# Regrouping the dense tiles into runs of sixteen: pair bases computed in setup, shifted tile keys, and the matching range checks and schedule constants

A Trainium2 kernel in raw Bass, reviewed for correctness before it was run.

## The reference

~~~python
import numpy as np
import jax
import jax.numpy as jnp
def _softmax(x, axis=-1):
    return jax.nn.softmax(x, axis=axis)
def _gelu(x):
    return jax.nn.gelu(x, approximate=True)
def _silu(x):
    return jax.nn.silu(x)
def _sigmoid(x):
    return jax.nn.sigmoid(x)
def _layernorm(x, axis=-1, eps=1e-05):
    m = jnp.mean(x, axis=axis, keepdims=True)
    v = jnp.var(x, axis=axis, keepdims=True)
    return (x - m) / jnp.sqrt(v + eps)
def _scatter_add(tgt, idx, src, axis=0):
    return tgt.at[idx].add(src)
def _segment_sum(src, seg, n):
    return jax.ops.segment_sum(src, seg, n)
kernel_name = 'mk_gnn_resnorm_d2_gnn_r16_9d10c2'
def setup_inputs(seed: int=0):
    np.random.seed(seed)
    _w = jnp.asarray
    def _rec_inputs():
        import jax
        import jax.numpy as jnp
        _gk = jax.random.key(seed)
        x = -0.0002117 + 1 * jax.random.normal(jax.random.fold_in(_gk, 1), (6250, 256), jnp.float32)
        _s = jax.random.randint(jax.random.fold_in(_gk, 2), (50000,), 0, 6250, jnp.int32)
        _d = jax.random.randint(jax.random.fold_in(_gk, 3), (50000,), 0, 6250, jnp.int32)
        _loop = jnp.arange(6250, dtype=jnp.int32)
        src = jnp.concatenate([_s, _d, _loop])
        dst = jnp.concatenate([_d, _s, _loop])
        _o = jnp.argsort(dst, stable=True)
        src = src[_o]
        dst = dst[_o]
        return (x, src, dst)
    x, src, dst = _rec_inputs()
    def _L0_gnn_setup():
        import jax, jax.numpy as jnp
        import numpy as np
        N_NODES = 6250
        N_EDGES = 20000
        D_IN, D_HID, D_OUT = (256, 1024, 256)
        BN_EPS = 1e-05
        key = jax.random.key(seed)
        ks = jax.random.split(key, 6)
        x = jax.random.normal(ks[0], (N_NODES, D_IN), dtype=jnp.float32)
        edge_index = jax.random.randint(ks[1], (2, N_EDGES), 0, N_NODES, dtype=jnp.int64)
        W1 = jax.random.normal(ks[2], (D_IN, D_HID), dtype=jnp.float32) * (1.0 / np.sqrt(D_IN))
        b1 = jnp.zeros((D_HID,), dtype=jnp.float32)
        gamma = jnp.ones((D_HID,), dtype=jnp.float32)
        beta = jnp.zeros((D_HID,), dtype=jnp.float32)
        W2 = jax.random.normal(ks[3], (D_HID, D_OUT), dtype=jnp.float32) * (1.0 / np.sqrt(D_HID))
        b2 = jnp.zeros((D_OUT,), dtype=jnp.float32)
        return {'x': x, 'edge_index': edge_index, 'W1': W1, 'b1': b1, 'gamma': gamma, 'beta': beta, 'W2': W2, 'b2': b2}
    _L0_gnn_all = _L0_gnn_setup()
    _L0_gnn_in = {k: v for k, v in _L0_gnn_all.items() if k in ('W1', 'b1', 'gamma', 'beta', 'W2', 'b2')}
    del _L0_gnn_all
    def _L1_gnn_setup():
        import jax, jax.numpy as jnp
        import numpy as np
        N, E, D, H = (625, 20000, 256, 256)
        key = jax.random.key(seed)
        ks = jax.random.split(key, 8)
        s = 1.0 / np.sqrt(D)
        return {'x': jax.random.normal(ks[0], (N, D), jnp.float32), 'edge_index': jax.random.randint(ks[1], (2, E), 0, N, dtype=jnp.int32), 'W1': jax.random.normal(ks[2], (H, D), jnp.float32) * s, 'b1': jnp.zeros((H,), jnp.float32), 'W2': jax.random.normal(ks[3], (H, H), jnp.float32) * s, 'b2': jnp.zeros((H,), jnp.float32), 'W3': jax.random.normal(ks[4], (H, H), jnp.float32) * s, 'b3': jnp.zeros((H,), jnp.float32)}
    _L1_gnn_all = _L1_gnn_setup()
    _L1_gnn_in = {k: v for k, v in _L1_gnn_all.items() if k in ('W1', 'b1', 'W2', 'b2', 'W3', 'b3')}
    del _L1_gnn_all
    return {'x': x, 'src': src, 'dst': dst, 'L0_gnn_W1': _L0_gnn_in['W1'], 'L0_gnn_b1': _L0_gnn_in['b1'], 'L0_gnn_gamma': _L0_gnn_in['gamma'], 'L0_gnn_beta': _L0_gnn_in['beta'], 'L0_gnn_W2': _L0_gnn_in['W2'], 'L0_gnn_b2': _L0_gnn_in['b2'], 'L1_gnn_W1': _L1_gnn_in['W1'], 'L1_gnn_b1': _L1_gnn_in['b1'], 'L1_gnn_W2': _L1_gnn_in['W2'], 'L1_gnn_b2': _L1_gnn_in['b2'], 'L1_gnn_W3': _L1_gnn_in['W3'], 'L1_gnn_b3': _L1_gnn_in['b3']}
def reference(x, src, dst, L0_gnn_W1, L0_gnn_b1, L0_gnn_gamma, L0_gnn_beta, L0_gnn_W2, L0_gnn_b2, L1_gnn_W1, L1_gnn_b1, L1_gnn_W2, L1_gnn_b2, L1_gnn_W3, L1_gnn_b3):
    import jax
    import jax.numpy as jnp
    def _L0_gnn_ref(x, edge_index, W1, b1, gamma, beta, W2, b2):
        import jax, jax.numpy as jnp
        import numpy as np
        N_NODES = 6250
        N_EDGES = 20000
        D_IN, D_HID, D_OUT = (256, 1024, 256)
        BN_EPS = 1e-05
        src, dst = (edge_index[0], edge_index[1])
        agg = jax.ops.segment_sum(x[src], dst, num_segments=x.shape[0])
        h = agg + x
        h1 = h @ W1 + b1
        mean = jnp.mean(h1, axis=0)
        var = jnp.mean(jnp.square(h1 - mean), axis=0)
        h1 = (h1 - mean) * jax.lax.rsqrt(var + BN_EPS) * gamma + beta
        h1 = jax.nn.relu(h1)
        out = jax.nn.relu(h1 @ W2 + b2)
        return out
    def _L1_gnn_ref(x, edge_index, W1, b1, W2, b2, W3, b3):
        import jax, jax.numpy as jnp
        import numpy as np
        N, E, D, H = (625, 20000, 256, 256)
        n = x.shape[0]
        loop = jnp.arange(n, dtype=edge_index.dtype)
        src = jnp.concatenate([edge_index[0], loop])
        dst = jnp.concatenate([edge_index[1], loop])
        deg = jax.ops.segment_sum(jnp.ones_like(dst, jnp.float32), dst, num_segments=n)
        dinv = jnp.where(deg > 0, jax.lax.rsqrt(deg), 0.0)
        norm = dinv[src] * dinv[dst]
        def layer(h, W, b):
            h = h @ W.T
            msg = h[src] * norm[:, None]
            agg = jax.ops.segment_sum(msg, dst, num_segments=n)
            return jax.nn.relu(agg + b)
        h = layer(x, W1, b1)
        h = layer(h, W2, b2)
        h = layer(h, W3, b3)
        return h
    edge_index = jnp.stack([src, dst])
    x = _layernorm(x + _L0_gnn_ref(x, edge_index, L0_gnn_W1, L0_gnn_b1, L0_gnn_gamma, L0_gnn_beta, L0_gnn_W2, L0_gnn_b2), axis=-1)
    x = _layernorm(x + _L1_gnn_ref(x, edge_index, L1_gnn_W1, L1_gnn_b1, L1_gnn_W2, L1_gnn_b2, L1_gnn_W3, L1_gnn_b3), axis=-1)
    return x
_drawn_inputs = setup_inputs
def setup_inputs(seed=0):
    import zlib
    import numpy as np
    out = dict(_drawn_inputs(seed))
    spreads = {'L0_gnn_b1': (0.0, 0.8),
     'L0_gnn_gamma': (1.0, 0.2),
     'L0_gnn_beta': (0.0, 0.1),
     'L0_gnn_b2': (0.0, 0.1),
     'L1_gnn_b1': (0.0, 0.314),
     'L1_gnn_b2': (0.0, 0.1),
     'L1_gnn_b3': (0.0, 0.1)}
    factors = {}
    for name, (base, spread) in spreads.items():
        noise = np.random.default_rng([zlib.crc32(name.encode()), seed]).standard_normal(out[name].shape)
        drawn = base * np.exp(spread * noise) if base else spread * noise
        out[name] = jnp.asarray(drawn.astype(out[name].dtype))
    for name, factor in factors.items():
        out[name] = (out[name] * factor).astype(out[name].dtype)
    return out
~~~

## The kernel before

This version passed the check below.

Parts that the change does not touch are left out, as marked.

~~~python
import itertools
from contextlib import ExitStack
import concourse.bass as bass
from concourse import mybir
F32 = mybir.dt.float32
BF16 = mybir.dt.bfloat16
F32R = mybir.dt.float32r
FP16 = mybir.dt.float16
I32 = mybir.dt.int32
U8 = mybir.dt.uint8
U16 = mybir.dt.uint16
U32 = mybir.dt.uint32
ALU = mybir.AluOpType
ACT = mybir.ActivationFunctionType
AX_X = mybir.AxisListType.X
P = 128
TILES = 8
SLOTS = 4
WIN = 128
CHUNK = 256
PAD_DST = 8192
EPS = 1e-5
MARGIN = 55
DENSE = ((0, 15), (29, 44), (58, 73), (84, 92))
HALF = 91
SUPER = 15
SPAN = 12
TALLY = 96
NARROW = 32
STRIPS = 4
HALVES = TILES // STRIPS
BLOCKS = 7
PAIRS = 4
HALVED = 2
UPPER = -4096
FRONT = 4
HALFRUNS = 4
QUAD = 4
SLOTS0 = 3
def gnn_kernel(nc, x, src, dst, w1, b1, gamma, beta, w2, b2, wl, bl, out):
    N, D = x.shape
    E = src.shape[0]
    HID = w1.shape[1]
    DH, HT = D // P, HID // P
    HP = HT // 2
    GE = TILES * P
    NG = -(-E // GE)
    TAIL = E - (NG - 1) * GE
    NWIN = -(-N // WIN)
    NCOL = max(N, NWIN * WIN) + WIN
    NB = -(-N // P)
    NCH = N // CHUNK
    REM = N - NCH * CHUNK
    BPC = CHUNK // P
    REMB = N - (NB - 1) * P
    HB = 8
    NHB = (NB - 1) // HB
    NROW = NHB + 1
    assert NG <= P and 0 < REM <= P and D == 2 * P and HT % 2 == 0 and NCH % 2 == 0
    assert N < PAD_DST - WIN and NB == NROW * BLOCKS and NB - 1 == NHB * HB
    ND = len(DENSE)
    DG = [g1 - g0 for g0, g1 in DENSE]
    DT = [n * TILES - (TILES // 2 if g1 - 1 == HALF else 0) for n, (g0, g1) in zip(DG, DENSE)]
    NSG = [-(-n // SUPER) for n in DT]
    G0, T0, S0 = ([sum(n[:d]) for d in range(ND + 1)] for n in (DG, DT, NSG))
    NT, NS, MSG = T0[ND], S0[ND], max(NSG)
    STEP = ND * NB
    assert all(g1 < NG for g0, g1 in DENSE) and 4 < NSG[0] and MSG <= 8
    SPARSE = [k for k in range(NG) if k == HALF or not any(g0 <= k < g1 for g0, g1 in DENSE)]
    NSP = len(SPARSE)
    NTP = G0[ND] * TILES
    assert NTP - NT == TILES // 2 and DENSE[-1][1] - 1 == HALF
    EVERY = list(range(NG))
    DLOADS = NB // BLOCKS
    ENDS = [9, 22, 35, NSP - 8]
    BEGUN = [0, 7, 14, 14]
    CLOSING = {i: 1 for i in range(NSP - 6, NSP - 1)}
    LATER = range(1, 4)
    STEPS_AT = {a: [[] for _ in range(NSP)] for a in LATER}
    BETWEEN = {a: [] for a in LATER}
    for a in LATER:
        for d in range(ND):
            g0, b0 = (ENDS[d - 1] + 1, 0) if d else (0, BEGUN[a])
            for b in range(b0, NB):
                STEPS_AT[a][g0 + (b - b0) * (ENDS[d] + 1 - g0) // (NB - b0)].append((a, d, b))
        early = [i for i in CLOSING for _ in range(CLOSING[i])] if a > 1 else []
        for b in range(BEGUN[a]):
# ... lines 88 to 91 left out
    def retire_plan(added, pairs):
        last = max(added)
        per = E / N
        ready = []
        for c in range(NCH + 1):
            lo, hi = c * CHUNK - MARGIN, (c + 1) * CHUNK + MARGIN
            ready.append((max(added[k] for k in range(NG) if k * GE < hi * per and (k + 1) * GE > lo * per), c))
        ready.sort()
        at, when = [[] for _ in range(last + 1)], 0
        for t, c in ready:
            when = max(t, when)
            when = min(when + (len(at[when]) > (when >= pairs)), last)
            at[when].append(c)
        return at
    def bounds(added, at):
        when = {c: t for t, cs in enumerate(at) for c in cs}
        least, most = [], []
        for k in range(NG):
            here = min(int((k + 0.5) * GE * N / E) // CHUNK, NCH)
            gone = [c for c in when if when[c] < added[k]]
            least.append(max([CHUNK * (c + 1) for c in gone if c < here], default=0))
            most.append(min([CHUNK * c for c in gone if c > here], default=PAD_DST))
            assert here not in gone
        return least, most
    RUNS0 = [divmod(j, 2) for j in range(HALFRUNS)]
    FIRST0 = [S0[d] + QUAD * q for d, q in RUNS0]
    assert all(NSG[d] == 2 * QUAD for d, q in RUNS0) and FIRST0 == list(range(0, QUAD * HALFRUNS, QUAD))
    TILES0 = QUAD * SUPER * HALFRUNS
    DGROUPS = [k for g0, g1 in DENSE for k in range(g0, g1)]
    LIGHT = DGROUPS[:TILES0 // TILES]
    HALFS = (DGROUPS[TILES0 // TILES] if TILES0 % TILES else None, HALF, HALF, HALF)
# ... lines 123 to 130 left out
    BEGIN = 2
    TURN = NS0 // 2 if HALFRUNS else BEGIN
    TILES_AT = [a + b for a, b in zip(spread(range(TILES0), BEGIN, TURN), spread(range(TILES0, NT), TURN, NS0 - 1))]
# ... lines 134 to 155 left out
    LEAST = [max(a, b) for a, b in zip(bound0[0], bound1[0])]
    MOST = [min(a, b) for a, b in zip(bound0[1], bound1[1])]
# ... lines 158 to 161 left out
    FIRST = [T0[d] + g * SUPER for d in range(ND) for g in range(NSG[d])]
    LAST = [T0[d] + min(DT[d], (g + 1) * SUPER) - 1 for d in range(ND) for g in range(NSG[d])]
    assert sum(TILES_AT, []) == list(range(NT))
    READ = 5
    PARTS_AT = [list(range(3 * s - 3, min(3 * s, NCH + 1))) if HALFRUNS and s else [] for s in range(NS0)]
    assert not HALFRUNS or (sum(PARTS_AT, []) == list(range(NCH + 1)) and not any(PARTS_AT[READY0 - 1:]))
    PLAN = []
    for s in range(NS0):
# ... lines 170 to 182 left out
        for n, m in enumerate(more):
            behind[(2 * n + 1) * len(work) // (2 * len(more))].append(m)
        PLAN.append([x for w, ms in zip(work, behind) for x in (w, *ms)])
    x1_d = nc.dram_tensor("x1_d", (N, D), F32).ap()
    tables = [nc.dram_tensor(f"table{i}_d", (N, D), F32).ap() for i in range(2)]
    parts = [nc.dram_tensor(f"parts{i}_d", (NB * P, HALVED * D), F32).ap() for i in range(2)]
    h_d = nc.dram_tensor("h_d", ((NCH + 1) * P, HT * CHUNK), F32).ap()
    NBP = NB + NB % 2
    ad_d = nc.dram_tensor("ad_d", (ND, P, MSG, NBP * P), U8).ap()
    assert (DLOADS - 1) * BLOCKS // 2 + PAIRS == NBP // 2 and BLOCKS < 2 * PAIRS
    src_d = nc.dram_tensor("src_d", (NG, GE), F32).ap()
    with ExitStack() as ctx:
        def sb(name, shape, dt=F32):
            return ctx.enter_context(nc.sbuf_tensor(name, shape, dt))
        def sem(name):
            return ctx.enter_context(nc.semaphore(name))
        ps = ctx.enter_context(nc.psum_tensor("ps", [P, 8, 512], F32))
        iota = sb("iota", [P, P])
        iotap = sb("iotap", [P, 1])
        ident = sb("ident", [P, P])
        ones = sb("ones", [P, 1])
        zeros = sb("zeros", [P, DH])
# ... lines 205 to 210 left out
        rel = sb("rel", [P, NG, TILES])
        dstt = sb("dstt", [P, NG, TILES], U16)
        lot = sb("lot", [P, G0[ND], TILES])
        keyt = sb("keyt", [P, G0[ND], TILES])
        ctl = sb("ctl", [1, NG], I32)
        offs = sb("offs", [1, NT], I32)
        bases = sb("bases", [1, NS], I32)
        early = sb("early", [1, 1], I32)
        least = sb("least", [1, 2, NG])
        LIMIT = (P - SPAN, SPAN - 1, -1, 0, TALLY - 1, 0, -1)
        LIMITS = len(LIMIT)
        limits = sb("limits", [1, LIMITS])
        worst = sb("worst", [1, 2 * LIMITS + 1])
        acc = sb("acc", [P, DH, NCOL])
        with nc.sbuf_tensor("ring", [P, SLOTS, TILES, D], F32) as ring:
            split0 = ring[:, SLOTS0, :, :].rearrange("p t d -> p (t d)").rearrange(
                "p (u b e d) -> p u b e d", u=2, b=BPC, e=HALVED)
        sb("ringlow", [P, SLOTS0, TILES, D])
        hbuf0 = sb("hbuf0", [P, QUAD, HALVED * D], F32R)
# ... lines 230 to 233 left out
        unread = sb("unread", [NG, GE], U8)
        tally = sb("tally", [NG, 2 + TALLY])
        shift = sb("shift", [P, NG, HALVES])
        deg = sb("deg", [NB, P])
# ... lines 238 to 245 left out
        with nc.sbuf_tensor("us", [P, 2, DH, CHUNK], F32) as us:
# ... lines 247 to 249 left out
        LEFT = WIN // 2
        TOOK = LEFT + 2 * WIN
        counted = turned[:, LEFT:TOOK]
        moved = turned[:, TOOK:TOOK + 2 * WIN]
        at = TOOK + 2 * WIN
        blockhot = turned[:, at:at + 1 + NB]
        shiftbits = turned[:, at + 1 + NB:at + 9 + NB]
        gmin_i = turned[:, at + 9 + NB:at + 10 + NB].bitcast(I32)
        assert TALLY <= WIN and at + 10 + NB <= 2 * DH * CHUNK
        lnst = sb("lnst", [P, BPC, 6])
        lnmv = sb("lnmv", [P, BPC, 2])
        lnstd = sb("lnstd", [P, BPC])
        lnrec = sb("lnrec", [P, BPC])
        gcol = sb("gcol", [NG, 4 + 4 * TILES])
        pcur = sb("pcur", [P, 1])
        relx = sb("relx", [P, TILES])
        u_at = [0]
        def part(region, n):
            u_at[0] += n
            return region[:, u_at[0] - n:u_at[0]]
        TB = 4
        JW = NBP // 2 * SPAN
        SETUP = 4 * GE + HALVES * P
        BUILD = max(SETUP, 2 * NBP * P // 4 + TB * (P // 2) + TB * (JW // 2))
        VCOLS = max(BUILD + P // 2 + JW // 2 + 2 * P + 3 * NTP, (2 * HALVED + 7) * BPC * D)
        vreg = sb("vreg", [P, VCOLS])
        u_at[0] = 0
        aclear = [part(vreg, NBP * P // 4) for _ in range(2)]
        ablk = [t.bitcast(U16).rearrange("p (b n) -> p b n", n=P) for t in aclear]
        lohot = part(vreg, TB * (P // 2)).bitcast(BF16).rearrange("p (s n) -> p s n", s=TB)
        jhot = part(vreg, TB * (JW // 2)).bitcast(BF16).rearrange("p (s n) -> p s n", s=TB)
        u_at[0] = BUILD
        iotal = part(vreg, P // 2).bitcast(FP16)
        iotaj = part(vreg, JW // 2).bitcast(FP16)
        rowt = part(vreg, 2 * P + 2 * NTP)[0:1, :]
        weight = part(vreg, NTP).rearrange("p (g t) -> p g t", t=TILES)
        u_at[0] = 0
        ts = part(vreg, 2 * BPC * D).rearrange("p (u b d) -> p u b d", u=2, b=BPC)
        x1s = part(vreg, 2 * BPC * D).rearrange("p (u b d) -> p u b d", u=2, b=BPC)
        split = part(vreg, 2 * BPC * HALVED * D).rearrange("p (u b e d) -> p u b e d", u=2, b=BPC, e=HALVED)
        ownrows = part(vreg, 2 * BPC * D).rearrange("p (u b d) -> p u b d", u=2, b=BPC)
        yt = part(vreg, BPC * D).rearrange("p (b d) -> p b d", b=BPC)
        assert u_at[0] <= VCOLS
        rel_f, lo_f, key_f, hi_f = (vreg[0:NG, i * GE:(i + 1) * GE] for i in range(4))
        mask_f = us[0:NG, :, :, :].rearrange("p s h n -> p (s h n)")
        DEGC = -(-NCOL // 8) * 8
        ACOLS = MSG * 2 * PAIRS * P // 4
        BCOLS = BLOCKS * HALVED * D
        KCOLS = DEGC + DH * HID + HT * (NCH + 1) * 6
        UCOLS = max(KCOLS + 2 * HT * CHUNK, 2 * ACOLS + BCOLS + 2 * MSG * P)
        u_at[0] = 0
        with nc.sbuf_tensor("ureg", [P, UCOLS], F32) as ureg:
            degrow = part(ureg, DEGC)
# ... lines 303 to 309 left out
        hbuf = sb("hbuf", [P, BLOCKS, HALVED * D], F32R)
        wide = sb("wide", [P, 2, MSG, P], F32R)
        assert ACOLS + BCOLS + 2 * MSG * P <= KCOLS
        abuf.append(sb("abuf1", [P, MSG, 2 * PAIRS * P], U8))
        sb("between", [P, KCOLS + HT * CHUNK - (2 * ACOLS + BCOLS + 2 * MSG * P)])
        quads = sb("quads", [P, 2, QUAD, 2 * PAIRS * P], U8)
        assert 2 * QUAD * 2 * PAIRS * P <= 4 * HT * CHUNK
        RAW = 3 * DH * D
        wraw = [acc[:, 1, NCOL - RAW + i * DH * D:NCOL - RAW + (i + 1) * DH * D].rearrange("p (h d) -> p h d", h=DH)
                for i in range(3)]
        shift_f = vreg[0:NG, 4 * GE:SETUP]
        flat = ring[:, :, :, :].rearrange("p s t d -> p (s t d)")
        hT = flat[:, 0:2 * HT * CHUNK].rearrange("p (b m n) -> p b m n", b=2, m=HT)
        w2_s = ring[:, SLOTS - 1, :, :]
        GS = TILES * D
# ... lines 325 to 402 left out
        SPOT, TURNS = END0 + 1, 19
        STATS_AT = list(range(NS0 - 2 - HT, NS0 - 2))
        WELL = len(sum(AT0[:STATS_AT[0]], []))
        EVEN, ODD = NCH // 2 + 1, NCH // 2
        STEPS = [9, 3, 3, 6]
        ADDED, NORMED = 2, 4
        STORES = [32, 16, 16, 16]
        WIDE = REM // 16 * 16
        slow_sems = retiring("x", True, True)
        slow = []
        for a in range(4):
            s = dict(slow_sems)
            before = max(a - 1, 0)
            s["zero"] = a * NCH1
            s["xzero"] = (a * EVEN, a * ODD)
# ... lines 418 to 426 left out
        for a in range(1, 4):
# ... lines 428 to 435 left out
            s["tbzero"] = tuple(16 * (a - 1) * n for n in (EVEN, ODD))
        assert ORDER1.index(NCH) >= NCH - 1
        block = ctx.enter_context(nc.Block())
        def blocks_stored(eng, n):
# ... lines 440 to 443 left out
            if not isinstance(n, int) or n > 0:
                eng.wait_ge(s, n)
        def order(eng, s, begun=0):
            n = [begun]
            def step(ins):
                n[0] += 1
                ins.then_inc(s, 1)
                eng.wait_ge(s, n[0])
            return step
        KEYS = 14
        def regular(eng):
            eng.wait_ge(s_key, KEYS)
            return eng.value_load(early[0:1, 0:1], min_val=0, max_val=1)
        def size(c):
            return REM if c == NCH else CHUNK
        def cols(c):
            return slice(c * CHUNK, c * CHUNK + size(c))
        def blocks(n):
            return [(b, min(P, n - b * P)) for b in range(-(-n // P))]
# ... lines 463 to 471 left out
        MORDER = ORDER0[:-3:-1] + sorted(ORDER0[:-2])
        MLOAD = 12
# ... lines 474 to 483 left out
        SOURCE = (x, tables[0], tables[1], tables[0])
        OWNBANK = (1, 0, 0, 0)
        BUILDBANK = 2
# ... lines 487 to 538 left out
        def _(sp):
# ... lines 540 to 546 left out
            for i, v in enumerate((b2, *bl)):
                sp.dma_start(bias_bc[:, i, :], v.rearrange("(a n) -> a n", a=1).to_broadcast([P, D])).then_inc(s_wts, 16)
            sp.wait_ge(s_edgef, 1)
            sp.dma_start(src_d[:, :], src_f).then_inc(s_srcst, 16)
# ... lines 551 to 575 left out
            if HALFRUNS:
                load_part(0)
                load_part(1)
            sp.wait_ge(s_key, KEYS)
            load_own(sp, 0, fast[0], 0, ORDER0[0])
            sp.wait_ge(s_bz, 1)
            for t in parts:
                sp.dma_start(t[N:NB * P, :], vreg[0:P - REMB, 0:HALVED * D]).then_inc(s_pad, 16)
            for work in PLAN:
                for what, n, pr in work:
# ... lines 586 to 686 left out
        def _(act):
# ... lines 688 to 717 left out
            def clear_block(g):
                wait(act, s_bst[g % 2], g // 2 * 16)
                act.copy(aclear[g % 2], zeros[:, 0:1].to_broadcast([P, NBP * P // 4])).then_inc(s_bz, 1)
            def widen0(k):
                m, bl = k // BLOCKS, k % BLOCKS
# ... lines 723 to 726 left out
            def general(a):
# ... lines 728 to 741 left out
                with act.Fori(0, NG) as k:
                    act.wait_ge(gx["gm"], (k + base) * NB + 1)
                    act.dma_start(srcx, src_d[bass.ds(k, 1), :].to_broadcast([P, GE])).then_inc(gx["src"], 16)
                    for m in range(NROW):
                        act.wait_ge(gx["gm"], (k + base) * NB + (m * HB + 1))
                        at = m * HB * P
                        if m < NHB:
# ... lines 749 to 821 left out
            def widen(k):
# ... lines 823 to 826 left out
                ns = NSG[k // NB % ND]
                act.copy(wide[:, k % 2, 0:ns, :], one_block(abuf[n % 2][:, 0:ns, :], n % DLOADS, bl)).then_inc(s_wide, 1)
                if bl == BLOCKS - 1 and n + 2 < 3 * ND * DLOADS:
                    load_block(n + 2)
# ... lines 831 to 861 left out
            for a in LATER:
# ... lines 863 to 868 left out
                r = 0
                for i in range(NSP):
                    keep_strips(a, i)
                    for step in STEPS_AT[a][i]:
# ... lines 873 to 885 left out
        def _(pe):
            for i, t in enumerate((src_f, rel_f, dst_f)):
                pe.wait_ge(s_edgef, 1 + (i > 0))
                for j in range(TILES):
                    ins = pe.transpose(ps[:, 2 * i + j // 4, (j % 4) * P:(j % 4) * P + NG],
                                       t[:, j * P:(j + 1) * P], ident[0:NG, 0:NG])
                    if j % 4 == 3:
                        ins.then_inc(s_ptr, 1)
            for u in range(HALVES):
                ins = pe.transpose(ps[:, 6, u * P:u * P + NG], shift_f[:, u * P:(u + 1) * P], ident[0:NG, 0:NG])
            ins.then_inc(s_ptr, 1)
            for i in range(2):
                ins = pe.matmul(ps[0:1, 7, i * P:i * P + NG], gcol[:, i:i + 1], ident[0:NG, 0:NG], start=True, stop=True)
            ins.then_inc(s_ptr, 1)
            pe.wait_ge(s_idx, 8)
            pe.wait_ge(s_wts, 16 * 11)
            for l in range(3):
                for ih in range(DH):
                    for oh in range(DH):
                        at = ih * D + oh * P
                        ins = pe.transpose(ps[:, 2 + l, at:at + P], wraw[l][:, oh, ih * P:(ih + 1) * P],
                                           ident[:, :])
                ins.then_inc(s_wtp, 1)
            pe.transpose(ps[:, 7, 0:3 * HT], bnrow[:, :], ident[0:3 * HT, 0:3 * HT]).then_inc(s_wtp, 1)
            pe.wait_ge(s_wtc, 4)
            def tile_keys():
                pe.wait_ge(s_key, 7)
                for i, t in enumerate((lo_f, key_f)):
                    for j in range(TILES):
                        pe.transpose(ps[:, 2 * i + j // 4, (j % 4) * P:(j % 4) * P + NG],
                                     t[:, j * P:(j + 1) * P], ident[0:NG, 0:NG])
                for i in range(2):
                    for d, (g0, g1) in enumerate(DENSE):
                        for j in range(TILES):
                            at = T0[d] + j * DG[d]
                            ins = pe.matmul(ps[0:1, 6 + i, at:at + DG[d]], gcol[:, 2 + i * TILES + j:3 + i * TILES + j],
                                            ident[0:NG, g0:g1], start=True, stop=True)
                ins.then_inc(s_kt, 1)
            def count(bank, one, hots):
# ... lines 925 to 935 left out
            def group_strips(a, i):
# ... lines 937 to 941 left out
                for u in used(a, i):
                    for j in range(STRIPS):
                        ins = pe.matmul(ps[j * NARROW:(j + 1) * NARROW, 4, u * D:(u + 1) * D],
                                        hot[:, n % 2, u * STRIPS + j, :], ring[:, i % slots, u * STRIPS + j, :],
                                        start=True, stop=True, tile_position=(0, j * NARROW))
                ins.then_inc(g["strip"], 1)
            def group_sums(a, i):
# ... lines 949 to 956 left out
            def build(t):
                pe.wait_ge(s_oh, t + 1)
                wait(pe, s_ba, t - 1)
                pe.matmul(ps[:, BUILDBANK + t % 2, 0:JW], lohot[:, t % TB, :], jhot[:, t % TB, :],
                          start=True, stop=True).then_inc(s_bm, 1)
            def dense_step0(k):
                j, b = k // NB, k % NB
# ... lines 964 to 1106 left out
            for a in LATER:
                s, r = fast[a], 0
                for step in BETWEEN[a]:
                    dense_step(*step)
                for i in range(NSP):
                    cs = AT1[i]
                    n = 0 if i - 1 in ENDS else 1
                    if cs:
                        transpose_own(a, s, r, cs[0])
# ... lines 1116 to 1126 left out
                with pe.If(flag < 1):
# ... lines 1128 to 1130 left out
                    if a < 3:
                        all_sums(True)
        @block.vector
        def _(dve):
            step = order(dve, s_setup)
            dve.wait_ge(s_const, 2)
            dve.tensor_scalar(ident[:, :], iota[:, :], iotap[:, :], None, ALU.is_equal)
            dve.wait_ge(s_edge[0], 48)
            dve.tensor_copy(src_f, src_i).then_inc(s_edgef, 1)
            dve.wait_ge(s_edge[1], 48)
            step(dve.tensor_copy(dst_f, dst_i))
            def by_edge(n, t):
                for e in range(2):
                    dve.wait_ge(s_ptr, 2 * n + e + 1)
                    dve.tensor_copy(t[:, 0:NG, 4 * e:4 * e + 4].rearrange("p g t -> p t g"),
                                    ps[:, 2 * n + e, :].rearrange("p (t g) -> p t g", g=P)[:, :, 0:NG]).then_inc(s_idx, 1)
            def by_tile(t):
                return t.rearrange("g (j e) -> g j e", e=P)
            by_edge(0, idx)
            tmin, tmax = gcol[:, 2:2 + TILES], gcol[:, 2 + TILES:2 + 2 * TILES]
            step(dve.tensor_reduce(tmin, by_tile(dst_f), AX_X, ALU.min))
            step(dve.tensor_reduce(gcol[:, 0:1], tmin, AX_X, ALU.min))
            dve.tensor_scalar(relg[:, :], dst_f, gcol[:, 0:1], 255.0, ALU.subtract, ALU.min).then_inc(s_relg, 1)
            dve.tensor_tensor(by_tile(rel_f), by_tile(dst_f), tmin.unsqueeze(2).to_broadcast([NG, TILES, P]), ALU.subtract)
            step(dve.tensor_scalar(gcol[:, 2 + 2 * TILES:2 + 3 * TILES], tmin, gcol[:, 0:1], None, ALU.subtract))
            for u in range(HALVES):
                at = 2 + 2 * TILES + u * STRIPS
                dve.tensor_tensor(shift_f[:, u * P:(u + 1) * P].rearrange("g (j n) -> g j n", n=NARROW),
                                  gcol[:, at:at + STRIPS].unsqueeze(2).to_broadcast([NG, STRIPS, NARROW]),
                                  iota[0:NG, 0:NARROW].unsqueeze(1).to_broadcast([NG, STRIPS, NARROW]), ALU.add)
            step(dve.scalar_tensor_tensor(out=mask_f, in0=dst_f, scalar=float(PAD_DST), in1=dst_f, op0=ALU.is_lt,
                                          op1=ALU.mult))
            step(dve.tensor_reduce(tmax, by_tile(mask_f), AX_X, ALU.max))
            spans, widest = gcol[:, 2 + 3 * TILES:2 + 4 * TILES], gcol[:, 2 + 4 * TILES:4 + 4 * TILES]
            step(dve.tensor_tensor(spans, tmax, tmin, ALU.subtract))
            step(dve.tensor_reduce(widest[:, 0:1], spans, AX_X, ALU.max))
            step(dve.tensor_scalar(widest[:, 1:2], widest[:, 0:1], float(NARROW), 2.0 * PAD_DST, ALU.is_ge, ALU.mult))
            step(dve.tensor_reduce(gcol[:, 1:2], tmax, AX_X, ALU.max))
            dve.tensor_tensor(gcol[:, 1:2], gcol[:, 1:2], widest[:, 1:2], ALU.max).then_inc(s_edgef, 1)
            by_edge(1, rel)
            by_edge(2, dstt)
            dve.wait_ge(s_ptr, 7)
            dve.tensor_copy(shift[:, :, :].rearrange("p g u -> p u g"),
                            ps[:, 6, 0:HALVES * P].rearrange("p (u g) -> p u g", g=P)[:, :, 0:NG]).then_inc(s_idx, 1)
            dve.wait_ge(s_ptr, 8)
            dve.tensor_scalar(ctl[:, :], ps[0:1, 7, 0:NG], 0.0, float(N - 1), ALU.max, ALU.min)
            dve.tensor_copy(rowt[:, 0:2 * P].rearrange("p (i g) -> p i g", i=2)[:, :, 0:NG],
                            ps[0:1, 7, 0:2 * P].rearrange("p (i g) -> p i g", i=2)[:, :, 0:NG]).then_inc(s_idx, 1)
            def tile_keys(step):
                step(dve.tensor_scalar(key_f.bitcast(I32), src_i, 2 * P - 1, None, ALU.bitwise_and))
                step(dve.tensor_copy(lo_f, key_f.bitcast(I32)))
                step(dve.tensor_scalar(key_f.bitcast(I32), src_i, PAD_DST - 2 * P, None, ALU.bitwise_and))
                step(dve.tensor_copy(hi_f, key_f.bitcast(I32)))
                step(dve.scalar_tensor_tensor(out=key_f, in0=hi_f, scalar=SPAN / (2 * P), in1=rel_f, op0=ALU.mult, op1=ALU.add))
            def tile_rows(step):
                dve.wait_ge(s_kt, 1)
                for i, t in enumerate((lot, keyt)):
                    for e in range(2):
                        for d, (g0, g1) in enumerate(DENSE):
                            dve.tensor_copy(t[:, G0[d]:G0[d + 1], 4 * e:4 * e + 4].rearrange("p g t -> p t g"),
                                            ps[:, 2 * i + e, :].rearrange("p (t g) -> p t g", g=P)[:, :, g0:g1])
                lows, tops = rowt[:, 2 * P:2 * P + NTP], rowt[:, 2 * P + NTP:2 * P + 2 * NTP]
                for i, t in enumerate((lows, tops)):
                    for d in range(ND):
                        t0, t1 = T0[d], T0[d] + DG[d] * TILES
                        ins = dve.tensor_copy(t[:, t0:t1].rearrange("p (g j) -> p j g", j=TILES),
                                              ps[0:1, 6 + i, t0:t1].rearrange("p (j g) -> p j g", g=DG[d]))
                ins.then_inc(s_kt, 1)
                dve.wait_ge(s_kt, 2)
                step(dve.tensor_scalar(weight, lot[:, :, :], float(P), float(P), ALU.is_ge, ALU.mult))
                dve.tensor_tensor(lot[:, :, :], lot[:, :, :], weight, ALU.subtract)
                step(dve.tensor_scalar(weight, weight, 255.0 / P, 1.0, ALU.mult, ALU.add))
                off, wide, less, past = (vreg[0:1, n * NT:(n + 1) * NT] for n in range(4))
                span, under, over = (vreg[0:1, 4 * NT + n * NG:4 * NT + (n + 1) * NG] for n in range(3))
                for g, (t0, t1) in enumerate(zip(FIRST, LAST)):
                    dve.tensor_scalar(bases[:, g:g + 1], lows[:, t0:t0 + 1], 0.0, float(N - 1), ALU.max, ALU.min)
                    dve.tensor_tensor(off[:, t0:t1 + 1], lows[:, t0:t1 + 1],
                                      lows[:, t0:t0 + 1].to_broadcast([1, t1 + 1 - t0]), ALU.subtract)
                dve.tensor_tensor(wide, tops[:, 0:NT], lows[:, 0:NT], ALU.subtract)
                dve.tensor_tensor(less, lows[:, 0:NT], tops[:, 0:NT], ALU.subtract)
                dve.tensor_tensor(span, rowt[:, P:P + NG], rowt[:, 0:NG], ALU.subtract)
                dve.tensor_tensor(under, least[:, 0, :], rowt[:, 0:NG], ALU.subtract)
                dve.tensor_tensor(over, rowt[:, P:P + NG], least[:, 1, :], ALU.subtract)
                step(dve.tensor_tensor(past[:, 0:NT - 1], tops[:, 0:NT - 1], lows[:, 1:NT], ALU.subtract))
                dve.tensor_scalar(offs[:, :], off, 0.0, float(P - SPAN), ALU.max, ALU.min)
                for n, t in enumerate((off, wide, less, past[:, 0:NT - 1], span, under, over)):
                    ins = dve.tensor_reduce(worst[:, n:n + 1], t, AX_X, ALU.max)
                step(ins)
                step(dve.tensor_tensor(worst[:, LIMITS:2 * LIMITS], worst[:, 0:LIMITS], limits[:, :], ALU.is_gt))
                step(dve.tensor_reduce(worst[:, 2 * LIMITS:2 * LIMITS + 1], worst[:, LIMITS:2 * LIMITS], AX_X, ALU.max))
                step(dve.tensor_scalar(early[:, :], worst[:, 2 * LIMITS:2 * LIMITS + 1], 0.5, None, ALU.is_lt))
            def one_hot(out, at):
                return dve.tensor_tensor(out, at.unsqueeze(2).to_broadcast([P, TILES, WIN]),
                                         iota[:, :].unsqueeze(1).to_broadcast([P, TILES, WIN]), ALU.is_equal)
            def add(a, start, bank, counting=False):
                if counting:
                    to = degrow[0:1, bass.ds(start, WIN)]
                    dve.tensor_tensor(to, to, bank[0:1, DH * WIN:DH * WIN + WIN], ALU.add)
                to = acc[:, :, bass.ds(start, WIN)]
                return dve.tensor_tensor(to, to, bank[:, 0:DH * WIN].rearrange("p (h n) -> p h n", h=DH), ALU.add)
            def columns(row, at, n, most):
                _, starts = nc.values_load_multi_w_load_instructions(
# ... lines 1233 to 1235 left out
            def make_hot(a, n, k):
                g = aggs[a]
                wait(dve, g["sum"], n - 1)
                dve.tensor_tensor(hot[:, n % 2, :, :], rel[:, k, :].unsqueeze(2).to_broadcast([P, TILES, NARROW]),
                                  iota[:, 0:NARROW].unsqueeze(1).to_broadcast([P, TILES, NARROW]), ALU.is_equal)
                dve.tensor_tensor(place[:, n % 2, :, :], shift[:, k, :].unsqueeze(2).to_broadcast([P, HALVES, WIN]),
                                  iota[:, :].unsqueeze(1).to_broadcast([P, HALVES, WIN]), ALU.is_equal).then_inc(g["hot"], 1)
            def add_group(a, i, k):
                g = aggs[a]
                start, = columns(ctl, k, 1, N - 1)
                wait(dve, g["acc"], i)
                dve.wait_ge(g["sum"], i + 1)
                add(a, start, ps[:, 5, :]).then_inc(g["acc"], 1)
            def degrees(step):
                first, last = tally[:, 0:TALLY + 1], tally[:, 1:TALLY + 2]
                dve.wait_ge(s_tally, TALLY)
                dve.memset(turned[:, 0:TOOK], 0.0)
                dve.memset(blockhot[:, 0:1], 0.0)
                dve.tensor_copy(gmin_i, gcol[:, 0:1])
                step(dve.tensor_tensor(moved[:, 0:TALLY + 1], last, first, ALU.subtract))
                step(dve.tensor_tensor(counted[:, 0:TALLY], moved[:, 1:TALLY + 1], moved[:, 0:TALLY], ALU.subtract))
                for k in range(7):
                    dve.tensor_scalar(shiftbits[:, k:k + 1].bitcast(I32), gmin_i, 1 << k, None, ALU.bitwise_and)
                step(dve.tensor_scalar(shiftbits[:, 7:8].bitcast(I32), gmin_i, PAD_DST - P, None, ALU.bitwise_and))
                step(dve.tensor_copy(shiftbits[:, 0:8], shiftbits[:, 0:8].bitcast(I32)))
                dve.tensor_scalar(shiftbits[:, 0:7], shiftbits[:, 0:7], 0.5, None, ALU.is_ge)
# ... lines 1262 to 1276 left out
            def add_tile(t, starts):
# ... lines 1278 to 1287 left out
                product = ps[:, BUILDBANK + t % 2, 0:JW].rearrange("p (q n) -> p q n", n=SPAN)
                dve.tensor_tensor(to, to, product, ALU.add).then_inc(s_ba, 1)
            def make_part(c):
                u = c % 2
# ... lines 1292 to 1300 left out
                step(dve.tensor_scalar(upper.bitcast(I32), t.bitcast(I32), UPPER, None, ALU.bitwise_and))
                dve.tensor_tensor(rest, t, upper, ALU.subtract).then_inc(s_part, 1)
            def add_quad(j, n):
                starts = columns(bases, FIRST0[j], QUAD, N - 1)
                dve.wait_ge(aggs[0]["acc"], n)
                dve.wait_ge(s_step0, (j + 1) * NB)
                for m, g in enumerate([*range(0, QUAD, 2), *range(1, QUAD, 2)]):
                    if g == 1:
                        dve.wait_ge(s_dacc0, QUAD * j + m)
                    to = acc[:, :, bass.ds(starts[g], P)]
                    dve.tensor_tensor(to, to, ps[:, 6:8, g * P:(g + 1) * P], ALU.add).then_inc(s_dacc0, 1)
                dve.wait_ge(s_dacc0, QUAD * (j + 1))
            def hidden_in(s, r, adds):
                dve.wait_ge(s["tt"], s["zero"] + r + 1)
                dve.wait_ge(*adds)
                to, n = acc[:, :, cols(ORDER0[r])], size(ORDER0[r])
                dve.tensor_tensor(to, to, halves(ps[:, OWNBANK[0], :], n), ALU.add).then_inc(s["owned"], 1)
            def hidden_out(s, r, pr):
                n = size(ORDER0[r])
# ... lines 1320 to 1334 left out
            def take(a, s, r, c, adds):
# ... lines 1336 to 1340 left out
                dve.tensor_tensor(us[:, u, :, 0:n], acc[:, :, cols(c)], halves(ps[:, OWNBANK[a], :], n),
                                  ALU.add).then_inc(s["owned"], 1)
            def rows_done(a, s, r, c):
                K, u, n = STEPS[a], r % 2, size(c)
# ... lines 1345 to 1387 left out
            def general(a):
# ... lines 1389 to 1396 left out
                def at_source(k, b):
                    dve.wait_ge(gx["gm"], k * NB + b + 1)
                    dve.tensor_scalar(ohx, srcx, pcur[:, :], None, ALU.is_equal).then_inc(gx["oh"], 1)
                    dve.wait_ge(gx["oh"], k * NB + b + 1)
                    dve.tensor_scalar(pcur[:, :], pcur[:, :], float(P), None, ALU.add)
                    dve.drain()
                with dve.Fori(0, NG) as n:
# ... lines 1404 to 1413 left out
                    with dve.Fori(0, NWIN) as w:
# ... lines 1415 to 1417 left out
                        dve.wait_ge(gx["sum"], k * NWIN + w + 2)
                        add(a, w * WIN, ps[:, 7, :], a == 0).then_inc(gx["acc"], 1)
                        dve.wait_ge(gx["acc"], k * NWIN + w + 2)
                for c in range(NCH + 1):
# ... lines 1422 to 1505 left out
            for a in range(1, 4):
                s, r, done = fast[a], 0, (a - 1) * NS
                make_hot(a, 0, SPARSE[0])
                for i, k in enumerate(SPARSE):
# ... lines 1510 to 1514 left out
                    if i in ENDS:
# ... lines 1516 to 1520 left out
                        for n, g in enumerate(order_g):
# ... lines 1522 to 1524 left out
                            dve.tensor_tensor(to, to, ps[:, 2 + g // 4 * 4:4 + g // 4 * 4, g % 4 * P:(g % 4 + 1) * P],
                                              ALU.add).then_inc(s_dacc, 1)
                        done += NSG[d]
                        dve.wait_ge(s_dacc, done)
# ... lines 1529 to 1533 left out
_INS = ['x', 'src', 'dst', 'L0_gnn_W1', 'L0_gnn_b1', 'L0_gnn_gamma', 'L0_gnn_beta', 'L0_gnn_W2', 'L0_gnn_b2',
        'L1_gnn_W1', 'L1_gnn_b1', 'L1_gnn_W2', 'L1_gnn_b2', 'L1_gnn_W3', 'L1_gnn_b3']
def kernel(**inputs):
# ... lines 1537 to 1542 left out
    for name in _INS:
        a = _np.ascontiguousarray(inputs[name])
        arrays[f"in_{name}_dram"] = a
        t[name] = nc.dram_tensor(f"in_{name}_dram", a.shape, _mybir.dt.from_np(a.dtype), kind="ExternalInput").ap()
    out = nc.dram_tensor("out_0_dram", t["x"].shape, _mybir.dt.float32, kind="ExternalOutput").ap()
# ... lines 1548 to 1553 left out
~~~

## The change

The dense part of the aggregation now packs 16 tiles (two whole groups) into each 128-column run instead of 15, so the same 28 runs cover 56 groups and the sparse list shrinks to 48. Late tiles of a run may start past column 116. Their write offset stays clamped at `P - SPAN`, and the excess, `late`, is added to the tile key, so only the real reach `tops - base` must stay within 127. The base of each group pair is spread to both groups by a small matmul of `pairm` with the group minima, and the half-used group disappears.

~~~diff
--- before.py
+++ after.py
@@ -20,11 +20,12 @@
 CHUNK = 256
 PAD_DST = 8192
 EPS = 1e-5
 MARGIN = 55
-DENSE = ((0, 15), (29, 44), (58, 73), (84, 92))
-HALF = 91
-SUPER = 15
+DENSE = ((0, 16), (28, 44), (56, 72), (82, 90))
+HALF = -1
+SUPER = 16
+PAIR = 2
 SPAN = 12
 TALLY = 96
 NARROW = 32
 STRIPS = 4
@@ -59,21 +60,22 @@
     assert NG <= P and 0 < REM <= P and D == 2 * P and HT % 2 == 0 and NCH % 2 == 0
     assert N < PAD_DST - WIN and NB == NROW * BLOCKS and NB - 1 == NHB * HB
     ND = len(DENSE)
     DG = [g1 - g0 for g0, g1 in DENSE]
-    DT = [n * TILES - (TILES // 2 if g1 - 1 == HALF else 0) for n, (g0, g1) in zip(DG, DENSE)]
+    DT = [n * TILES for n in DG]
     NSG = [-(-n // SUPER) for n in DT]
     G0, T0, S0 = ([sum(n[:d]) for d in range(ND + 1)] for n in (DG, DT, NSG))
     NT, NS, MSG = T0[ND], S0[ND], max(NSG)
     STEP = ND * NB
     assert all(g1 < NG for g0, g1 in DENSE) and 4 < NSG[0] and MSG <= 8
     SPARSE = [k for k in range(NG) if k == HALF or not any(g0 <= k < g1 for g0, g1 in DENSE)]
     NSP = len(SPARSE)
     NTP = G0[ND] * TILES
-    assert NTP - NT == TILES // 2 and DENSE[-1][1] - 1 == HALF
+    assert SUPER == PAIR * TILES and NG % PAIR == 0
+    assert all(g0 % PAIR == 0 and g1 % PAIR == 0 for g0, g1 in DENSE)
     EVERY = list(range(NG))
     DLOADS = NB // BLOCKS
-    ENDS = [9, 22, 35, NSP - 8]
+    ENDS = [8, 20, 32, NSP - 8]
     BEGUN = [0, 7, 14, 14]
     CLOSING = {i: 1 for i in range(NSP - 6, NSP - 1)}
     LATER = range(1, 4)
     STEPS_AT = {a: [[] for _ in range(NSP)] for a in LATER}
@@ -216,9 +218,9 @@
         offs = sb("offs", [1, NT], I32)
         bases = sb("bases", [1, NS], I32)
         early = sb("early", [1, 1], I32)
         least = sb("least", [1, 2, NG])
-        LIMIT = (P - SPAN, SPAN - 1, -1, 0, TALLY - 1, 0, -1)
+        LIMIT = (P - 1, SPAN - 1, -1, 0, TALLY - 1, 0, -1)
         LIMITS = len(LIMIT)
         limits = sb("limits", [1, LIMITS])
         worst = sb("worst", [1, 2 * LIMITS + 1])
         acc = sb("acc", [P, DH, NCOL])
@@ -259,9 +261,9 @@
         lnst = sb("lnst", [P, BPC, 6])
         lnmv = sb("lnmv", [P, BPC, 2])
         lnstd = sb("lnstd", [P, BPC])
         lnrec = sb("lnrec", [P, BPC])
-        gcol = sb("gcol", [NG, 4 + 4 * TILES])
+        gcol = sb("gcol", [NG, 5 + 5 * TILES])
         pcur = sb("pcur", [P, 1])
         relx = sb("relx", [P, TILES])
         u_at = [0]
         def part(region, n):
@@ -282,8 +284,9 @@
         iotal = part(vreg, P // 2).bitcast(FP16)
         iotaj = part(vreg, JW // 2).bitcast(FP16)
         rowt = part(vreg, 2 * P + 2 * NTP)[0:1, :]
         weight = part(vreg, NTP).rearrange("p (g t) -> p g t", t=TILES)
+        pairm = vreg[0:NG, u_at[0] - NTP:u_at[0] - NTP + NG]
         u_at[0] = 0
         ts = part(vreg, 2 * BPC * D).rearrange("p (u b d) -> p u b d", u=2, b=BPC)
         x1s = part(vreg, 2 * BPC * D).rearrange("p (u b d) -> p u b d", u=2, b=BPC)
         split = part(vreg, 2 * BPC * HALVED * D).rearrange("p (u b e d) -> p u b e d", u=2, b=BPC, e=HALVED)
@@ -449,9 +452,9 @@
                 n[0] += 1
                 ins.then_inc(s, 1)
                 eng.wait_ge(s, n[0])
             return step
-        KEYS = 14
+        KEYS = 15
         def regular(eng):
             eng.wait_ge(s_key, KEYS)
             return eng.value_load(early[0:1, 0:1], min_val=0, max_val=1)
         def size(c):
@@ -894,10 +897,10 @@
             for u in range(HALVES):
                 ins = pe.transpose(ps[:, 6, u * P:u * P + NG], shift_f[:, u * P:(u + 1) * P], ident[0:NG, 0:NG])
             ins.then_inc(s_ptr, 1)
             for i in range(2):
-                ins = pe.matmul(ps[0:1, 7, i * P:i * P + NG], gcol[:, i:i + 1], ident[0:NG, 0:NG], start=True, stop=True)
-            ins.then_inc(s_ptr, 1)
+                pe.matmul(ps[0:1, 7, i * P:i * P + NG], gcol[:, i:i + 1], ident[0:NG, 0:NG], start=True, stop=True)
+            pe.matmul(ps[0:NG, 7, 2 * P:2 * P + 1], pairm, gcol[:, 0:1], start=True, stop=True).then_inc(s_ptr, 1)
             pe.wait_ge(s_idx, 8)
             pe.wait_ge(s_wts, 16 * 11)
             for l in range(3):
                 for ih in range(DH):
@@ -908,9 +911,9 @@
                 ins.then_inc(s_wtp, 1)
             pe.transpose(ps[:, 7, 0:3 * HT], bnrow[:, :], ident[0:3 * HT, 0:3 * HT]).then_inc(s_wtp, 1)
             pe.wait_ge(s_wtc, 4)
             def tile_keys():
-                pe.wait_ge(s_key, 7)
+                pe.wait_ge(s_key, 8)
                 for i, t in enumerate((lo_f, key_f)):
                     for j in range(TILES):
                         pe.transpose(ps[:, 2 * i + j // 4, (j % 4) * P:(j % 4) * P + NG],
                                      t[:, j * P:(j + 1) * P], ident[0:NG, 0:NG])
@@ -1146,8 +1149,10 @@
                                     ps[:, 2 * n + e, :].rearrange("p (t g) -> p t g", g=P)[:, :, 0:NG]).then_inc(s_idx, 1)
             def by_tile(t):
                 return t.rearrange("g (j e) -> g j e", e=P)
             by_edge(0, idx)
+            dve.tensor_copy(pairm.rearrange("p (q e) -> p q e", e=PAIR),
+                            ident[0:NG, 0:NG].rearrange("p (q e) -> p q e", e=PAIR)[:, :, 0:1].to_broadcast([NG, NG // PAIR, PAIR]))
             tmin, tmax = gcol[:, 2:2 + TILES], gcol[:, 2 + TILES:2 + 2 * TILES]
             step(dve.tensor_reduce(tmin, by_tile(dst_f), AX_X, ALU.min))
             step(dve.tensor_reduce(gcol[:, 0:1], tmin, AX_X, ALU.min))
             dve.tensor_scalar(relg[:, :], dst_f, gcol[:, 0:1], 255.0, ALU.subtract, ALU.min).then_inc(s_relg, 1)
@@ -1175,14 +1180,19 @@
             dve.wait_ge(s_ptr, 8)
             dve.tensor_scalar(ctl[:, :], ps[0:1, 7, 0:NG], 0.0, float(N - 1), ALU.max, ALU.min)
             dve.tensor_copy(rowt[:, 0:2 * P].rearrange("p (i g) -> p i g", i=2)[:, :, 0:NG],
                             ps[0:1, 7, 0:2 * P].rearrange("p (i g) -> p i g", i=2)[:, :, 0:NG]).then_inc(s_idx, 1)
+            base, late = gcol[:, 4 + 4 * TILES:5 + 4 * TILES], gcol[:, 5 + 4 * TILES:5 + 5 * TILES]
+            step(dve.tensor_copy(base, ps[0:NG, 7, 2 * P:2 * P + 1]))
+            step(dve.tensor_scalar(late, tmin, base, float(P - SPAN), ALU.subtract, ALU.subtract))
+            step(dve.tensor_scalar(late, late, 0.0, None, ALU.max))
             def tile_keys(step):
                 step(dve.tensor_scalar(key_f.bitcast(I32), src_i, 2 * P - 1, None, ALU.bitwise_and))
                 step(dve.tensor_copy(lo_f, key_f.bitcast(I32)))
                 step(dve.tensor_scalar(key_f.bitcast(I32), src_i, PAD_DST - 2 * P, None, ALU.bitwise_and))
                 step(dve.tensor_copy(hi_f, key_f.bitcast(I32)))
                 step(dve.scalar_tensor_tensor(out=key_f, in0=hi_f, scalar=SPAN / (2 * P), in1=rel_f, op0=ALU.mult, op1=ALU.add))
+                step(dve.tensor_tensor(by_tile(key_f), by_tile(key_f), late.unsqueeze(2).to_broadcast([NG, TILES, P]), ALU.add))
             def tile_rows(step):
                 dve.wait_ge(s_kt, 1)
                 for i, t in enumerate((lot, keyt)):
                     for e in range(2):
@@ -1199,22 +1209,24 @@
                 dve.wait_ge(s_kt, 2)
                 step(dve.tensor_scalar(weight, lot[:, :, :], float(P), float(P), ALU.is_ge, ALU.mult))
                 dve.tensor_tensor(lot[:, :, :], lot[:, :, :], weight, ALU.subtract)
                 step(dve.tensor_scalar(weight, weight, 255.0 / P, 1.0, ALU.mult, ALU.add))
-                off, wide, less, past = (vreg[0:1, n * NT:(n + 1) * NT] for n in range(4))
-                span, under, over = (vreg[0:1, 4 * NT + n * NG:4 * NT + (n + 1) * NG] for n in range(3))
+                off, wide, less, past, reach = (vreg[0:1, n * NT:(n + 1) * NT] for n in range(5))
+                span, under, over = (vreg[0:1, 5 * NT + n * NG:5 * NT + (n + 1) * NG] for n in range(3))
                 for g, (t0, t1) in enumerate(zip(FIRST, LAST)):
                     dve.tensor_scalar(bases[:, g:g + 1], lows[:, t0:t0 + 1], 0.0, float(N - 1), ALU.max, ALU.min)
                     dve.tensor_tensor(off[:, t0:t1 + 1], lows[:, t0:t1 + 1],
+                                      lows[:, t0:t0 + 1].to_broadcast([1, t1 + 1 - t0]), ALU.subtract)
+                    dve.tensor_tensor(reach[:, t0:t1 + 1], tops[:, t0:t1 + 1],
                                       lows[:, t0:t0 + 1].to_broadcast([1, t1 + 1 - t0]), ALU.subtract)
                 dve.tensor_tensor(wide, tops[:, 0:NT], lows[:, 0:NT], ALU.subtract)
                 dve.tensor_tensor(less, lows[:, 0:NT], tops[:, 0:NT], ALU.subtract)
                 dve.tensor_tensor(span, rowt[:, P:P + NG], rowt[:, 0:NG], ALU.subtract)
                 dve.tensor_tensor(under, least[:, 0, :], rowt[:, 0:NG], ALU.subtract)
                 dve.tensor_tensor(over, rowt[:, P:P + NG], least[:, 1, :], ALU.subtract)
                 step(dve.tensor_tensor(past[:, 0:NT - 1], tops[:, 0:NT - 1], lows[:, 1:NT], ALU.subtract))
                 dve.tensor_scalar(offs[:, :], off, 0.0, float(P - SPAN), ALU.max, ALU.min)
-                for n, t in enumerate((off, wide, less, past[:, 0:NT - 1], span, under, over)):
+                for n, t in enumerate((reach, wide, less, past[:, 0:NT - 1], span, under, over)):
                     ins = dve.tensor_reduce(worst[:, n:n + 1], t, AX_X, ALU.max)
                 step(ins)
                 step(dve.tensor_tensor(worst[:, LIMITS:2 * LIMITS], worst[:, 0:LIMITS], limits[:, :], ALU.is_gt))
                 step(dve.tensor_reduce(worst[:, 2 * LIMITS:2 * LIMITS + 1], worst[:, LIMITS:2 * LIMITS], AX_X, ALU.max))
~~~

## The check

The check is the build for the chip, then a run in the instruction-level simulator with its race detector on. The run must end, and the outputs must be finite and agree with the reference within bounds. The ways it can end:

A. it passes
B. a data race: two accesses to the same memory (SBUF, PSUM or DRAM) that nothing orders, a PSUM bank conflict among them
C. a semaphore race: a wait that different increments can meet, or an increment or clear that is not ordered with a wait and can change what the wait sees
D. deadlock or hang: instructions wait on each other for ever, whether the build finds the cycle, the simulator stops, or the run times out
E. NaN or inf turns up in an output or on the way
F. wrong values: finite, but they differ from the reference by more than the check allows
G. a read of memory that was never written or still holds another tile's data, or an access out of bounds
H. the build refuses the kernel: no space, an operand or instruction that the hardware rules do not allow, or a check of the builder such as low-precision accumulation
I. the chip stops the program with an error

## The review, before the run

**Geometry.**
- NG = 104 and the DENSE sizes are 16, 16, 16, 8. DT is 128, 128, 128, 64, NSG is 8, 8, 8, 4, NS stays 28, and NT = NTP = 448.
- Key rows reach column 448 of a 512-column bank. FIRST0 is still 0, 4, 8, 12, TILES0 = 256, and `TILES0 % TILES` is 0.
- Every dense range starts on an even group, so each run is exactly one pair.

**Key arithmetic.**
- `pairm[k, 2q+e] = ident[k, 2q]`, so the matmul gives `gmin[2q]` to both groups. This equals `lows[t0]` because dst is sorted.
- With `offs` clamped to 116 and `late = max(0, tmin - base - 116)`, the key column is `rel + late`. For a late tile it is at most 11 exactly when reach is at most 127, which is the new `LIMIT[0] = P - 1`.
- Mean reach is about 120.4 with deviation about 2.6. A run over 127 is possible but unlikely, and it falls back to the general path.

**gcol.** `widest` ends at column 36, `base` is 36 and `late` is 37 to 44, inside the width of 45. `tmin` is not overwritten.

**vreg.**
- `pairm` lies in the first 104 columns of `weight`. It is written before the second `s_edgef` increment, which PE awaits. `weight` is rewritten only after `s_ptr` 8 and `s_kt` 1, so this is ordered.
- The check scratch grows to 5·448 + 3·104 = 2552 columns and now touches `key_f`. PE has read `key_f` before `s_kt` reaches 1. The scratch stays below `lohot` at 3200.
- The scratch already overlapped both `aclear` blocks, so no new hazard is visible there.

**Semaphores.**
- `s_ptr` still totals 8, with the last increment on the pair matmul. PE order covers the two matmuls before it.
- `tile_keys` gains one `s_key` step, matched by `pe.wait_ge(s_key, 8)` and `KEYS = 15`.
- The three new `s_setup` steps are counted by the closure.

**Space.** The new shapes cost roughly 600 bytes per partition. Parts of the allocation are not shown, so this is not fully closed. Scheduling asserts in the omitted lines are likewise unseen.

**PSUM bank 7, the place that deserves the least trust.**
- The pair matmul writes `ps[0:NG, 7, 2 * P:2 * P + 1]`, in the bank holding the min/max rows.
- DVE reads the rows with the `ctl` and `rowt` instructions. The `rowt` copy carries `.then_inc(s_idx, 1)`. The `s_idx` increments are 2 + 2 + 2 from `by_edge`, 1 for `shift` and 1 here, making 8.
- Only after that does DVE issue `step(dve.tensor_copy(base, ps[0:NG, 7, 2 * P:2 * P + 1]))`.
- PE's permission to reuse these banks is `pe.wait_ge(s_idx, 8)`. It then waits for weights, does twelve transposes into banks 2 to 4, and runs `pe.transpose(ps[:, 7, 0:3 * HT], bnrow[:, :], ...)`.
- The next visible wait, `pe.wait_ge(s_wtc, 4)`, comes after that transpose. The new read's `s_setup` step is awaited by DVE alone, and no shown line makes PE wait for it. `s_wts` counts weight loads.
- Before the change, the eighth `s_idx` increment followed every bank-7 read in this phase. Now one read falls outside it.
- The columns are disjoint (0 to 23 against 256), so the value of `base` is safe. The Trainium skill's page on PSUM says a TensorE write and a VectorE read collide per bank and 32-partition quadrant, whatever the columns. Both accesses cover quadrants 0 to 3.
- The twelve transposes probably delay the write past the short copy, but that is timing, not ordering. A detector working by bank and ordering reports it; one working by bytes or actual overlap would not.

Moving the `s_idx` increment behind the `base` copy would close it.

Chances: A 36%, B 46%, C 2%, D 3%, E 1%, F 3%, G 1%, H 7%, I 1%.
Forecast: B.

## The result

The version failed with a data race.

~~~text
PsumBankConflict: PSUM bank conflict (core 0): PE WRITE(ps) and the earlier DVE READ(ps) both use PSUM bank 7, partitions 0-31, and nothing orders them: the earlier instruction is DVE instruction #28 and engine PE is only synchronized with DVE instructions through #27. Two engines may not access one 2048-byte PSUM bank within the same 32-partition quadrant at the same time, reads included and whether or not their bytes overlap (here partitions 0-103 on DVE and 0-127 on PE): the bank is one single-ported RAM per partition and the hardware does not arbitrate. On trn2 the NEFF runs to completion and NRT reports TRAINIUM_NC_ERROR_TYPE_PSUM_COLLISION (NRT_EXEC_COMPLETED_WITH_ERR, code 1004), a colliding read can return corrupted data and a colliding Activation or DVE write is mostly dropped; measured for every pairing of a PE write, an Activation read or write and a DVE read or write in one block, clean across quadrants and across banks. Order the two with a semaphore wait, or put them on different banks. (neuron-cc's scheduler fences such pairs, in a pass concourse does not run; Tile serializes the accesses to each PSUM bank.)
Prior Instruction I-28767 : DVE TensorCopy out=[dt.float32@gcol_set+36:[[45, 104], [1, 1]]] in=[dt.float32@ps_set+3840:[[4096, 104], [1, 1]]]  update:S[s_setup]++1
Current Instruction I-12479 :  PE Matmult out=[dt.float32@ps_set+3584:[[4096, 128], [1, 24]]] in=[dt.float32@ident_set:[[128, 24], [1, 24]], dt.float32@bnrow_set:[[128, 24], [1, 128]]] start_tensor_calc=True stop_tensor_calc=True is_transpose=True tile_size=(32, 128) tile_position=(0, 0)  update:S[s_wtp]++1
~~~

## The repair

A later version passed the same check. Against the failing version:

~~~diff
--- before.py
+++ after.py
@@ -1172,23 +1172,24 @@
             step(dve.tensor_scalar(widest[:, 1:2], widest[:, 0:1], float(NARROW), 2.0 * PAD_DST, ALU.is_ge, ALU.mult))
             step(dve.tensor_reduce(gcol[:, 1:2], tmax, AX_X, ALU.max))
             dve.tensor_tensor(gcol[:, 1:2], gcol[:, 1:2], widest[:, 1:2], ALU.max).then_inc(s_edgef, 1)
             by_edge(1, rel)
             by_edge(2, dstt)
             dve.wait_ge(s_ptr, 7)
             dve.tensor_copy(shift[:, :, :].rearrange("p g u -> p u g"),
                             ps[:, 6, 0:HALVES * P].rearrange("p (u g) -> p u g", g=P)[:, :, 0:NG]).then_inc(s_idx, 1)
             dve.wait_ge(s_ptr, 8)
+            base = gcol[:, 4 + 4 * TILES:5 + 4 * TILES]
+            step(dve.tensor_copy(base, ps[0:NG, 7, 2 * P:2 * P + 1]))
             dve.tensor_scalar(ctl[:, :], ps[0:1, 7, 0:NG], 0.0, float(N - 1), ALU.max, ALU.min)
             dve.tensor_copy(rowt[:, 0:2 * P].rearrange("p (i g) -> p i g", i=2)[:, :, 0:NG],
                             ps[0:1, 7, 0:2 * P].rearrange("p (i g) -> p i g", i=2)[:, :, 0:NG]).then_inc(s_idx, 1)
-            base, late = gcol[:, 4 + 4 * TILES:5 + 4 * TILES], gcol[:, 5 + 4 * TILES:5 + 5 * TILES]
-            step(dve.tensor_copy(base, ps[0:NG, 7, 2 * P:2 * P + 1]))
+            late = gcol[:, 5 + 4 * TILES:5 + 5 * TILES]
             step(dve.tensor_scalar(late, tmin, base, float(P - SPAN), ALU.subtract, ALU.subtract))
             step(dve.tensor_scalar(late, late, 0.0, None, ALU.max))
             def tile_keys(step):
                 step(dve.tensor_scalar(key_f.bitcast(I32), src_i, 2 * P - 1, None, ALU.bitwise_and))
                 step(dve.tensor_copy(lo_f, key_f.bitcast(I32)))
                 step(dve.tensor_scalar(key_f.bitcast(I32), src_i, PAD_DST - 2 * P, None, ALU.bitwise_and))
                 step(dve.tensor_copy(hi_f, key_f.bitcast(I32)))
                 step(dve.scalar_tensor_tensor(out=key_f, in0=hi_f, scalar=SPAN / (2 * P), in1=rel_f, op0=ALU.mult, op1=ALU.add))
                 step(dve.tensor_tensor(by_tile(key_f), by_tile(key_f), late.unsqueeze(2).to_broadcast([NG, TILES, P]), ALU.add))
~~~

## Which parts matter

Each of these was run through the same check:

- only the part of the repair at lines 1181 to 1181 (from `dve.tensor_scalar(ctl[:, :], ps[0:1, 7, 0:NG], 0.0, float(N - 1), ALU.`) of the failing version: failed with a data race, as before

## Why

The fault is a PSUM read added after the point at which the Tensor engine is told that bank 7 is free. The pair matmul `pe.matmul(ps[0:NG, 7, 2 * P:2 * P + 1], pairm, gcol[:, 0:1], start=True, stop=True).then_inc(s_ptr, 1)` puts the pair bases into bank 7, beside the two rows of minima and maxima. After `dve.wait_ge(s_ptr, 8)` the Vector engine reads that bank three times, in this order:

1. the `ctl` scalar operation;
2. the `rowt` copy, which carries `.then_inc(s_idx, 1)`;
3. the new `step(dve.tensor_copy(base, ps[0:NG, 7, 2 * P:2 * P + 1]))`.

The increments of `s_idx` are two for each of the three `by_edge` calls, one for `shift` and one for `rowt`. The eighth is therefore on the `rowt` copy, ahead of the `base` copy.

The Tensor engine goes on at `pe.wait_ge(s_idx, 8)`, passes `pe.wait_ge(s_wts, 16 * 11)`, writes twelve transposes into banks 2 to 4, and then runs `pe.transpose(ps[:, 7, 0:3 * HT], bnrow[:, :], ident[0:3 * HT, 0:3 * HT])`. Its next wait, `pe.wait_ge(s_wtc, 4)`, stands after that transpose. The `base` copy increments only `s_setup`, and `step` makes the Vector engine alone wait for it. Nothing orders the transpose after the copy.

The message agrees to the number. Counting the Vector instructions of the printed block from the `ident` operation as 1, the `shift` copy is 25, `ctl` is 26, `rowt` is 27 and the `base` copy is 28. The tool says that the Tensor engine is "only synchronized with DVE instructions through #27".

The offsets match too. `ps_set+3840` is 7 · 512 + 256, the `base` column, and `ps_set+3584` is column 0 of bank 7, where the transpose writes 24 columns. The columns are disjoint, but both accesses use bank 7 and the same quadrants, and the check works by bank and quadrant.

The repair does two things. It inserts the `base` copy directly after `dve.wait_ge(s_ptr, 8)`, and it deletes the copy that followed the `rowt` increment. The `base` copy is then instruction 26, and `step` waits for its completion before `ctl` and `rowt` are issued. The eighth `s_idx` increment now comes after every bank 7 read of this phase, so the existing `pe.wait_ge(s_idx, 8)` covers the new one. This is a cure: a real order stands between the read and the write, and the check itself is untouched.

The run of one part shows that the insertion alone is not enough. With only that part applied, the old copy still stands after the increment, and the check failed with a data race as before. So the deletion of the late read is needed. The deletion alone was not run; as printed it would leave `base` undefined where `late` is computed.

Splitting `base, late = ...` into two assignments is bookkeeping that follows from the move. The two `late` instructions read only `gcol`, so they play no part in the conflict. The new run lengths, the limits, `KEYS` and the larger `gcol` stayed as they were in the version that passed.

Leaving the copy in place and moving the eighth `s_idx` increment behind it should give the Tensor engine the same order; this was not run. The evidence does not settle whether the two accesses ever met in time, because the check reports missing order and not an overlap.

## On a chip

It could do harm: the Trainium skill's PSUM page reports that a Tensor engine write and a Vector engine read in one bank and quadrant at the same moment raise `PSUM_COLLISION` (status 1004), disjoint columns included, and that colliding reads mostly get wrong data, less of it for smaller footprints; a read of one column such as this is not listed by itself. A wrong `base` could then shift the tile keys through `late`. The harm needs the two to overlap in time, and nothing shown says that they would, since a weight wait and twelve transposes stand between the wait on `s_idx` and the write.

## The review in hindsight

The review named the exact pair of instructions and chose the right letter. The deciding step was to count the `s_idx` increments to eight, see that "one read falls outside it", and check that `pe.wait_ge(s_wtc, 4)` comes after the bank 7 transpose while `s_setup` is awaited by the Vector engine alone.

One sentence is a real flaw: "The columns are disjoint (0 to 23 against 256), so the value of `base` is safe." Disjoint columns protect the stored bytes from being overwritten, but not the read. The PSUM page the review cites in the next sentence counts accesses to disjoint columns as collisions and also says that colliding readers mostly get wrong data. Disjoint columns therefore do not show that the value of `base` is safe when the two accesses meet.

The proposed fix, moving the increment behind the `base` copy, should give the Tensor engine the same order as the repair, but it was not run.

## What to carry to other kernels

When a change adds a PSUM read and that bank is freed for the next engine by a semaphore increment on a compute instruction of the reading engine, as here, find that increment and check that the new read comes before it in that engine's program order. A semaphore that only the reading engine waits on orders nothing by itself for the Tensor engine. Compare accesses by bank and 32-partition quadrant, because disjoint columns do not keep a collision away. When a read is moved ahead of the increment, remove the old one as well: adding the early copy alone still failed.
